# A change to a kernel

A Trainium2 kernel in raw Bass. Each change is traced through the code before it is run; then its result is given, and at the end why.

## The inputs

From the reference program:

~~~python
kernel_name = 'mk_xattn_ffn_d1_seqx_r8_b68cb5'
~~~

The reference program's inputs, by name, type and shape:

~~~text
x: float32 [8, 256, 128]
ctx_1024: float32 [8, 256, 128]
L0_xattn_W_Q: float32 [128, 128]
L0_xattn_W_K: float32 [128, 128]
L0_xattn_W_V: float32 [128, 128]
L0_xattn_W_O: float32 [128, 128]
L0_ffn_Wr: float32 [128, 8]
L0_ffn_br: float32 [8]
L0_ffn_W1: float32 [8, 128, 256]
L0_ffn_b1: float32 [8, 256]
L0_ffn_W2: float32 [8, 256, 128]
L0_ffn_b2: float32 [8, 128]
~~~

## The kernel

This version passes the check below. Parts that the changes do not touch are left out, as marked.

~~~python
from contextlib import ExitStack
import concourse.bass as bass
from concourse import mybir
F32 = mybir.dt.float32
F32R = mybir.dt.float32r
BF16 = mybir.dt.bfloat16
U32 = mybir.dt.uint32
I32 = mybir.dt.int32
ALU = mybir.AluOpType
ACT = mybir.ActivationFunctionType
AX = mybir.AxisListType
# ... lines 12 to 20 stand in the diff
    H, DH = 8, D // 8
    E = br.shape[0]
    HID = 2 * D
    TT = S // P
    NT = B * TT
    HC = HID // P
    PAIRS = H // 2
    UNITS = TT * TT
    HQ = H * P
    BANK = 512
# ... lines 31 to 35 left out
    group_of = {b: g for g, members in enumerate(GROUPS) for b in members}
    region = [len(members) * S for members in GROUPS]
    tiles = [2 * len(members) * TT + E - 1 for members in GROUPS]
    first_tile = [sum(tiles[:g]) for g in range(len(GROUPS))]
    MAXT = -(-max(tiles) // 4) * 4
    BUFS, Y_BUFS, H_BUFS = 6, 6, 3
    with ExitStack() as stack:
        def sb(name, shape, dt=F32):
            return stack.enter_context(nc.sbuf_tensor(name, shape, dt))
        def ps(name, shape, dt=F32):
            return stack.enter_context(nc.psum_tensor(name, shape, dt))
        def sem(name):
            return stack.enter_context(nc.semaphore(name))
        ident = sb("ident", [P, P])
        neg_ident = sb("neg_ident", [P, P], F32R)
# ... lines 51 to 56 stand in the diff
        e_row = [sb(f"e_row{g}", [P, E]) for g in range(len(GROUPS))]
        neg_half = sb("neg_half", [P, 2 * B])
        fill = sb("fill", [P, ROW])
        w_qkvo = sb("w_qkvo", [P, 4, D])
# ... lines 61 to 68 left out
        ln1_neg = sb("ln1_neg", [P, NT])
        ln1_off = sb("ln1_off", [P, NT])
        minus_one = sb("minus_one", [P, NT])
        xn = sb("xn", [P, 3, TT, D])
        xnT = sb("xnT", [P, S])
        q_parts = sb("q_parts", [P, 2, S], F32R)
# ... lines 75 to 81 stand in the diff
        e_sb = sb("e_sb", [P, UNITS, HQ])
        half_sum = sb("half_sum", [P, HQ // 2])
# ... lines 84 to 87 left out
        attn = sb("attn", [P, 2, TT, H, S])
        headsT = sb("headsT", [P, S])
        x1 = sb("x1", [P, NT, D])
        ln2_stats = sb("ln2_stats", [P, TT, 6])
        ln2_mv = sb("ln2_mv", [P, TT, 2])
        ln2_var = sb("ln2_var", [P, TT])
# ... lines 94 to 107 stand in the diff
        pos_f = sb("pos_f", [P, 2, TT])
        pos = sb("pos", [P, 2, NT], U32)
        xg = [nc.dram_tensor(f"xg{g}", (E * region[g], ROW), F32, kind="Internal").ap() for g in range(len(GROUPS))]
        ytok = nc.dram_tensor("ytok", (2 * B * S, D), F32, kind="Internal").ap()
# ... lines 112 to 146 left out
        post_ps = ps("post_ps", [P, BANK])
# ... lines 148 to 160 left out
        k_done, k_hi_made, k_lo_made = sem("k_done"), sem("k_hi_made"), sem("k_lo_made")
        q_spilled, k_spilled, k_spilled2 = sem("q_spilled"), sem("k_spilled"), sem("k_spilled2")
        k_stack_in, q_stack_in = [sem("k_stack_in0"), sem("k_stack_in1")], [sem("q_stack_in0"), sem("q_stack_in1")]
        v_done, v_taken = sem("v_done"), sem("v_taken")
        scores_done, max_made, shifted, exp_made = (
            sem("scores_done"), sem("max_made"), sem("shifted"), sem("exp_made"))
        sum_step = sem("sum_step")
        sum_made = [sem(f"sum_made{u}") for u in range(UNITS)]
# ... lines 169 to 174 stand in the diff
            sem("ln1_off_step"), sem("ln1_off_made"), sem("ln2_off_made"))
        k_low_done, q_low_done = sem("k_low_done"), sem("q_low_done")
        x1T_done, x1T_taken, logits_done, logits_made = (
            sem("x1T_done"), sem("x1T_taken"), sem("logits_done"), sem("logits_made"))
        router_step, chosen_made, rank_done, slot_made, slot_step, pos_made = (
            sem("router_step"), sem("chosen_made"), sem("rank_done"), sem("slot_made"), sem("slot_step"), sem("pos_made"))
        gap_made, count_made, table_step, where_done, where_made = (
            sem("gap_made"), sem("count_made"), sem("table_step"), sem("where_done"), sem("where_made"))
        table_made, dup_step, skip_made = sem("table_made"), sem("dup_step"), sem("skip_made")
        filled = [sem(f"filled{g}") for g in range(len(GROUPS))]
# ... lines 185 to 187 left out
        xg_done, xgT_taken, h_done, relu_made, y_done, ids_made, y_made = (
# ... lines 189 to 193 left out
        def wait(eng, semaphore, n):
            if n > 0:
                eng.wait_ge(semaphore, n)
        def group_end(b):
            return b == GROUPS[group_of[b]][-1]
# ... lines 199 to 201 left out
        def last_of_group(n):
            g, at = group_at(n)
            return first_tile[g] + tiles[g] - 1
        def steps_before(i):
            return sum(FFN_STEPS.get(j, 0) for j in range(i))
# ... lines 207 to 223 stand in the diff
            return h_ps[:, 0:P] if b < EARLY else e_rcp[:, u, :]
        def hidden(n):
            if roomy(n) and n % 2:
# ... lines 227 to 232 left out
        def y_ps(n):
            if roomy(n) and n % 2:
                return score_ps[:, 0, BANK:BANK + P]
            return xy_ps[:, 0:P]
        SLOTS = UNITS * B
        PERIODS = B + 2
        def pool_sums(n):
# ... lines 240 to 246 stand in the diff
        def _(sp):
            def spill_k(b):
                sp.wait_ge(k_hi_made, b + 1)
                sp.wait_ge(k_lo_made, b + 1)
                for part, spilled in enumerate((k_spilled, k_spilled2)):
                    src = k_parts[:, part, :].bitcast(F32).unsqueeze(1).to_broadcast([P, 2, S])
# ... lines 253 to 311 left out
            def copy_rows(b):
                sp.wait_ge(x1n_made, b + 1)
# ... lines 314 to 320 stand in the diff
                        spill_k(b + 2)
                    if u == 2:
                        load_k_stack(b + 2)
# ... lines 324 to 330 stand in the diff
                for m in range(loads_before(n), loads_before(n + 1)):
                    load_tile(m)
# ... lines 333 to 348 left out
            spill_q(1)
            load_k_stack(1)
# ... lines 351 to 357 stand in the diff
            for b in GROUPS[0]:
                load_y(b)
            for n in range(tiles[0] + 8, sum(tiles)):
                load_tile(n)
            for b in GROUPS[0]:
# ... lines 363 to 370 left out
        def _(pe):
# ... lines 372 to 387 left out
            def transpose_xn(b):
# ... lines 389 to 391 left out
                for t in range(TT):
                    mm = nc.tensor.transpose(kv_ps[:, t * P:(t + 1) * P], xn[:, b % 3, t, :], ident[:])
# ... lines 394 to 397 left out
            def project_v(b):
                pe.wait_ge(q_hi_made, max(b + 1, 2))
                pe.wait_ge(q_lo_made, max(b + 1, 2))
                wait(pe, v_taken, b)
                for t in range(TT):
                    mm = nc.tensor.matmul(kv_ps[:, t * P:(t + 1) * P], ctxT[:, b, t * P:(t + 1) * P],
                                          w_qkvo[:, 2, :], start=True, stop=True)
                mm.then_inc(v_done, 1)
            def scores(b, u):
                n, kt, qt = UNITS * b + u, u // TT, u % TT
# ... lines 408 to 411 left out
                for j in range(PAIRS):
                    mm = nc.tensor.matmul(
# ... lines 414 to 417 left out
            def subtract_max(b, u):
                pe.wait_ge(max_made, UNITS * b + u + 1)
                m4 = shift_m[:, u % 2, :].unsqueeze(1).to_broadcast([P, BANK // P, P])
                for half in range(2):
                    mm = nc.tensor.matmul(score_ps[:, u % 2, half * BANK:(half + 1) * BANK], neg_ident[:], m4,
                                          start=False, stop=True, skip_group_check=True)
                mm.then_inc(shifted, 1)
            def head_sum(b, u):
                if not 0 <= b < B or sum_by(b, u) != "pe":
# ... lines 427 to 432 stand in the diff
                mm.then_inc(sum_made[u], 1)
            def attend_values(b):
                pe.wait_ge(attn_made, UNITS * (b + 1))
                pe.wait_ge(v_taken, b + 1)
                wait(pe, slot_made, b)
                if b and group_end(b - 1):
                    pe.wait_ge(count_made, group_of[b - 1] + 1)
                for odd in range(2):
# ... lines 441 to 447 stand in the diff
            def project_out(b):
                pe.wait_ge(heads_taken, b + 1)
                for t in range(TT):
                    mm = nc.tensor.matmul(post_ps[:, t * P:(t + 1) * P], headsT[:, t * P:(t + 1) * P],
                                          w_qkvo[:, 3, :], start=True, stop=True)
                mm.then_inc(wo_done, 1)
            def transpose_x1(b):
                pe.wait_ge(x1_made, b + 1)
                pe.wait_ge(x1n_made, b + 1)
                for t in range(TT):
                    mm = nc.tensor.transpose(post_ps[:, t * P:(t + 1) * P], xrow[:, TT * b + t, 0, 0:D], ident[:])
                mm.then_inc(x1T_done, 1)
            def route(b):
                if b == 0:
                    pe.wait_ge(small_in, 32)
                pe.wait_ge(x1T_taken, b + 1)
                for t in range(TT):
                    mm = nc.tensor.matmul(post_ps[:, t * E:(t + 1) * E], x1T[:, t * P:(t + 1) * P], wr_sb[:],
                                          start=True, stop=True)
                mm.then_inc(logits_done, 1)
            def rank(b):
                g = group_of[b]
                if b == 0:
                    pe.wait_ge(pool_made, 1)
                pe.wait_ge(chosen_made, b + 1)
                at, head = TT * b, TT * GROUPS[g][0]
                nc.tensor.matmul(post_ps[:, 32:32 + TT * E], before[:], chosen[:, at:at + TT, :].rearrange("p t e -> p (t e)"),
                                 start=True, stop=False, skip_group_check=True)
                for t in range(head, at):
                    nc.tensor.matmul(post_ps[:, 32:32 + TT * E], ones[:], chosen[:, t:t + 1, :].to_broadcast([P, TT, E]),
                                     start=False, stop=False, skip_group_check=True)
                nc.tensor.matmul(post_ps[:, 32 + E:32 + 2 * E], ones[:], chosen[:, at, :], start=False, stop=True,
                                 skip_group_check=True).then_inc(rank_done, 1)
                if group_end(b):
                    pe.wait_ge(slot_made, b + 1)
                    for t in range(head, at + TT):
                        mm = nc.tensor.matmul(post_ps[:, 64:64 + E], ones[:], chosen[:, t, :], start=(t == head),
                                              stop=(t == at + TT - 1), skip_group_check=True)
                    mm.then_inc(rank_done, 1)
# ... lines 487 to 509 left out
            def expert_up(n):
                pe.wait_ge(wb_in[n % BUFS], 16 * (n // BUFS + 1))
                pe.wait_ge(xgT_taken, n + 1)
                pe.wait_ge(attn_made, UNITS * EARLY)
                wait(pe, relu_made, n - 1 if roomy(n) and roomy(n - 1) else n)
                for c in range(HC):
                    mm = nc.tensor.matmul(hidden(n)[:, c * P:(c + 1) * P], wb[:, n % BUFS, c * P:(c + 1) * P],
                                          xgT[:, n % 3, :], start=True, stop=True)
                mm.then_inc(h_done, 1)
# ... lines 519 to 525 stand in the diff
                mm.then_inc(y_done, 1)
            def place_table(g):
# ... lines 528 to 530 left out
                for c in range(3):
                    mm = nc.tensor.matmul(table_ps(g)[:, c * MAXT:(c + 1) * MAXT], where_f[:, c:c + 1].to_broadcast([P, P]),
                                          ident[:, 0:MAXT], start=True, stop=True)
                mm.then_inc(where_done, 1)
            def step(k):
                if tile_at(k, 0) is not None:
                    find_experts(tile_at(k, 0))
                    transpose_tile(tile_at(k, 0))
                if tile_at(k, 1) is not None:
                    expert_up(tile_at(k, 1))
                if tile_at(k, 2) is not None:
                    expert_down(tile_at(k, 2))
            def turn(n):
                b, u = divmod(n, UNITS)
                old, done, coming = b - 2, b - 1, b + 2
                if n == TABLE_TURNS[0]:
                    place_table(0)
                elif n == TABLE_TURNS[1]:
                    place_table(1)
                if u == 1:
                    if coming < B:
# ... lines 552 to 566 stand in the diff
                    if coming < B:
                        transpose_xn(coming)
# ... lines 569 to 590 stand in the diff
            project_k(0)
            transpose_xn(0)
# ... lines 593 to 596 left out
            scores(0, 0)
            scores(0, 1)
# ... lines 599 to 605 stand in the diff
        @block.scalar
        def _(act):
            def take(dst, src, done, b, made):
                act.wait_ge(done, b + 1)
                nc.scalar.activation(dst, src, ACT.Copy).then_inc(made, 1)
            def normalise(dst, src, off, rstd, t):
                return nc.scalar.activation(dst, src, ACT.Identity, bias=off[:, t:t + 1], scale=rstd[:, t:t + 1])
            def make_xn(b):
                act.wait_ge(ln1_off_made, 1 if b == 2 else 2)
                wait(act, xnT_done, b - 2)
                for t in range(TT * b, TT * b + TT):
# ... lines 617 to 622 stand in the diff
                op.then_inc(x1n_made, 1)
            def take_k_lo(b):
                act.wait_ge(k_low_done, b - 1)
                nc.scalar.activation(k_parts[:, 1, :], kv_ps[:, 0:S], ACT.Copy).then_inc(k_lo_made, 1)
            def take_q_lo(b):
                act.wait_ge(q_low_done, b - 1)
                nc.scalar.activation(q_parts[:, 1, :], kv_ps[:, 0:S], ACT.Copy).then_inc(q_lo_made, 1)
            def take_k_hi(b):
                wait(act, k_spilled, 16 * b)
                wait(act, k_spilled2, 16 * b)
                take(k_parts[:, 0, :], kv_ps[:, 0:S], k_done, b, k_hi_made)
            def take_xnT(b):
                wait(act, q_done, b)
                take(xnT[:], kv_ps[:, 0:S], xnT_done, b, xnT_taken)
            def take_q_hi(b):
# ... lines 638 to 647 stand in the diff
                act.wait_ge(shifted, n + 1)
                wait(act, attn_made, n - 3)
                nc.scalar.activation(e_sb[:, u, :], score_ps[:, u % 2, :], ACT.Exp, scale=SCALE).then_inc(exp_made, 1)
            def invert_sum(b, u):
# ... lines 652 to 654 left out
                nc.scalar.activation(log_sum[:, u, :], src, ACT.Ln).then_inc(log_made, 1)
# ... lines 656 to 658 left out
            def take_heads(b):
                wait(act, wo_done, b)
                take(headsT[:], post_ps[:, 0:S], av_done, b, heads_taken)
            def take_x1T(b):
                wait(act, logits_done, b)
                take(x1T[:], post_ps[:, 0:S], x1T_done, b, x1T_taken)
# ... lines 665 to 667 left out
            def relu(n):
                act.wait_ge(h_done, n + 1)
                wait(act, y_done, n - H_BUFS + 1)
# ... lines 671 to 674 left out
            def step(k):
                if tile_at(k, 0) is not None:
                    take_xgT(tile_at(k, 0))
# ... lines 678 to 684 stand in the diff
                b, u = divmod(n, UNITS)
# ... lines 686 to 714 stand in the diff
                    if coming < B:
                        take_q_hi(coming)
# ... lines 717 to 723 stand in the diff
            x_rows = x.rearrange("b (t p) d -> p (b t) d", p=P)
            act.dma_start(x_all[:, TT:2 * TT, :], x_rows[:, TT:2 * TT, :]).then_inc(x1_in, 16)
            act.dma_start(ctxT[:, 1, :], ctx_t[1]).then_inc(ctx_in[1], 16)
            act.dma_start(ctxT[:, 2, :], ctx_t[2]).then_inc(ctx_in[2], 16)
            act.dma_start(x_all[:, 2 * TT:NT, :], x_rows[:, 2 * TT:NT, :]).then_inc(x_in, 16)
            act.dma_start(wr_sb[:], wr).then_inc(small_in, 16)
            act.dma_start(br_sb[:], br.unsqueeze(0).to_broadcast([P, E])).then_inc(small_in, 16)
# ... lines 731 to 734 left out
            take_xnT(1)
            take_q_hi(1)
# ... lines 737 to 743 stand in the diff
            for k in range(tiles[0] + 2, sum(tiles) + 4):
                step(k)
        @block.vector
        def _(dve):
# ... lines 748 to 763 left out
            def add_residual(b):
                dve.wait_ge(wo_done, b + 1)
                nc.vector.tensor_tensor(x1[:, TT * b:TT * b + TT, :].rearrange("p t d -> p (t d)"), post_ps[:, 0:S],
                                        x_all[:, TT * b:TT * b + TT, :].rearrange("p t d -> p (t d)"),
                                        ALU.add).then_inc(x1_made, 1)
            def ln2(b):
                dve.wait_ge(x1_made, b + 1)
                for t in range(TT):
                    op = nc.vector.bn_stats(ln2_stats[:, t, :], x1[:, TT * b + t, :])
                op.then_inc(ln2_step, 1)
                dve.wait_ge(ln2_step, 2 * b + 1)
                for t in range(TT):
# ... lines 776 to 782 stand in the diff
                dve.wait_ge(q_hi_made, b + 1)
                nc.vector.tensor_tensor(q_parts[:, 1, :], kv_ps[:, 0:S], q_parts[:, 0, :].bitcast(F32),
                                        ALU.subtract).then_inc(q_lo_made, 1)
            def k_lo(b):
                wait(dve, k_spilled2, 16 * b)
                dve.wait_ge(k_hi_made, b + 1)
                nc.vector.tensor_tensor(k_parts[:, 1, :], kv_ps[:, 0:S], k_parts[:, 0, :].bitcast(F32),
                                        ALU.subtract).then_inc(k_lo_made, 1)
# ... lines 791 to 794 left out
            def head_sum(b, u):
                if sum_by(b, u) != "dve":
                    return
                dve.wait_ge(exp_made, UNITS * b + u + 1)
                nc.vector.tensor_reduce(e_sum[:, u, :], e_sb[:, u, :].rearrange("p (h q) -> p q h", h=H),
                                        AX.X, ALU.add).then_inc(sum_made[u], 1)
            def normalize(b, u):
                kt, qt = u // TT, u % TT
                dve.wait_ge(rcp_made, UNITS * b + u + 1)
                if u == 0:
                    wait(dve, av_done, b - 1)
                nc.vector.tensor_tensor(attn[:, b % 2, kt, :, qt * P:(qt + 1) * P],
                                        e_sb[:, u, :].rearrange("p (h q) -> p h q", h=H),
# ... lines 808 to 840 stand in the diff
                nc.vector.tensor_tensor(slot[:], post_ps[:, 32:32 + TT * E].rearrange("p (t e) -> p t e", e=E),
# ... lines 842 to 852 stand in the diff
                nc.vector.tensor_copy(count[:], post_ps[:, 64:64 + E]).then_inc(count_made, 1)
            def make_table(g):
                steps = iter(range(TABLE_STEPS * g + 1, TABLE_STEPS * (g + 1) + 1))
                def made(op):
                    op.then_inc(table_step, 1)
                    dve.wait_ge(table_step, next(steps))
# ... lines 859 to 889 left out
            def take_table(g):
                dve.wait_ge(where_done, g + 1)
                nc.vector.tensor_copy(where[g][:], table_ps(g)[:, 0:2 * MAXT].rearrange("p (c n) -> p c n", c=2)).then_inc(where_made, 1)
                nc.vector.tensor_scalar(is_dup[:], table_ps(g)[:, 2 * MAXT:3 * MAXT], row_no[:, 0:1], 0.0, ALU.add,
                                        ALU.is_lt).then_inc(dup_step, 1)
                dve.wait_ge(dup_step, g + 1)
                nc.vector.tensor_scalar(skip[g][:], is_dup[:], float(NOWHERE), None, ALU.mult).then_inc(skip_made, 1)
            def give_y(n):
# ... lines 898 to 900 left out
                wait(dve, y_sent[n % Y_BUFS], 16 * (n // Y_BUFS))
                dve.wait_ge(xt_in[n % BUFS], 16 * (n // BUFS + 1))
                nc.vector.tensor_tensor(ids[:, n % Y_BUFS:n % Y_BUFS + 1], xt[:, n % BUFS, D:D + 1].bitcast(U32), skip[g][:, at:at + 1],
                                        ALU.max).then_inc(ids_made, 1)
                dve.wait_ge(y_done, n + 1)
                nc.vector.tensor_tensor(y[:, n % Y_BUFS, :], y_ps(n), wb[:, n % BUFS, B2_AT:B2_AT + D], ALU.add).then_inc(y_made, 1)
            def give_step(k):
                if tile_at(k, 2) is not None:
# ... lines 909 to 914 stand in the diff
                nc.vector.reciprocal(gate1[:, at], gap_exp1[:, at]).then_inc(gate_step, 1)
                dve.wait_ge(gate_step, 2 * g + 2)
                nc.vector.tensor_tensor(gate2[:, at], gate1[:, at], gap_exp[:, at], ALU.mult).then_inc(gates_made, 1)
            def combine(b):
                g = group_of[b]
# ... lines 920 to 935 left out
            def turn(n):
                b, u = divmod(n, UNITS)
                old, done = b - 2, b - 1
                if 0 < n < SLOTS:
# ... lines 940 to 971 stand in the diff
            ln1(0, TT, 0)
# ... lines 973 to 976 left out
            nc.vector.tensor_scalar(neg_ident[:], ident[:], -1.0, None, ALU.mult).then_inc(neg_ident_made, 1)
# ... lines 978 to 981 left out
            nc.vector.memset(v_pad[:], 0.0).then_inc(v_zeroed, 1)
            q_lo(1)
# ... lines 984 to 990 stand in the diff
            make_gates(0)
            make_gates(1)
            for k, n in enumerate(range(tiles[0] + 8, sum(tiles))):
                if k % 2 == 0 and k // 2 < len(GROUPS[0]):
                    combine(GROUPS[0][k // 2])
# ... lines 996 to 999 left out
        def _(pool):
# ... lines 1001 to 1012 left out
            def head_sum(b, u):
                if sum_by(b, u) != "pool":
                    return
                at = 2 * pool_sums(UNITS * b + u)
                pool.wait_ge(exp_made, UNITS * b + u + 1)
                e = e_sb[:, u, :]
                nc.gpsimd.tensor_tensor(half_sum[:], e[:, 0:HQ // 2], e[:, HQ // 2:HQ], ALU.add).then_inc(sum_step, 1)
                pool.wait_ge(sum_step, at + 1)
                nc.gpsimd.tensor_tensor(quarter_sum[:], half_sum[:, 0:HQ // 4], half_sum[:, HQ // 4:HQ // 2],
                                        ALU.add).then_inc(sum_step, 1)
                pool.wait_ge(sum_step, at + 2)
                nc.gpsimd.tensor_tensor(e_sum[:, u, :], quarter_sum[:, 0:P], quarter_sum[:, P:2 * P],
                                        ALU.add).then_inc(sum_made[u], 1)
            def ln2_end(b):
                pool.wait_ge(ln2_var_made, b + 1)
                wait(pool, x1n_made, b)
                nc.gpsimd.tensor_tensor(ln2_rstd[:], ln2_var[:], neg_half[:, 0:TT], ALU.pow).then_inc(ln2_rstd_made, 1)
# ... lines 1030 to 1045 stand in the diff
            def send_y(n):
                pool.wait_ge(ids_made, n + 1)
                pool.wait_ge(y_made, n + 1)
                nc.gpsimd.indirect_dma_start(
                    ytok, bass.IndirectOffsetOnAxis(ap=ids[:, n % Y_BUFS:n % Y_BUFS + 1], axis=0), y[:, n % Y_BUFS, :], None,
                    bounds_check=2 * B * S - 1, oob_is_err=False).then_inc(y_sent[n % Y_BUFS], 16)
            def send_step(k):
                if tile_at(k, 2) is not None:
# ... lines 1054 to 1070 stand in the diff
            nc.gpsimd.memset(ident[:], 0.0).then_inc(ident_zeroed, 1)
            pool.wait_ge(ident_zeroed, 1)
            nc.gpsimd.affine_select(out=ident[:], in_=ident[:], compare_op=ALU.not_equal, fill=1.0, base=0,
                                    pattern=[[-1, P]], channel_multiplier=1).then_inc(ident_made, 1)
# ... lines 1075 to 1082 left out
            nc.gpsimd.affine_select(out=before[:], in_=ones[:], compare_op=ALU.is_gt, fill=0.0, base=0,
                                    pattern=[[1, P]], channel_multiplier=-1).then_inc(const_step, 1)
            nc.gpsimd.affine_select(out=tri[:], in_=tri[:], compare_op=ALU.is_ge, fill=0.0, base=0,
                                    pattern=[[1, E], [-1, E]], channel_multiplier=0).then_inc(const_step, 1)
            nc.gpsimd.iota(fill[:, D:D + 1].bitcast(I32), pattern=[[0, 1]], base=NOWHERE,
                           channel_multiplier=1).then_inc(const_step, 1)
            ln1_rest(2 * TT, 3 * TT, 2)
            ln1_rest(3 * TT, NT, 3)
            for n in range(2 * B):
                c, b = n // B, n % B
                op = nc.gpsimd.iota(xrow[:, TT * b:TT * b + TT, c, D].bitcast(I32), pattern=[[P, TT]],
                                    base=c * B * S + b * S, channel_multiplier=1)
# ... lines 1095 to 1100 stand in the diff
                nc.gpsimd.iota(e_row[g][:], pattern=[[region[g], E]], base=0, channel_multiplier=0,
                               allow_small_or_imprecise_dtypes=True)
# ... lines 1103 to 1109 stand in the diff
def kernel(x, ctx_1024, L0_xattn_W_Q, L0_xattn_W_K, L0_xattn_W_V, L0_xattn_W_O, L0_ffn_Wr, L0_ffn_br,
           L0_ffn_W1, L0_ffn_b1, L0_ffn_W2, L0_ffn_b2):
# ... lines 1112 to 1114 left out
    E, HID = L0_ffn_b1.shape
# ... lines 1116 to 1141 left out
~~~

## The check

Each version is built for the chip and then run in the instruction-level simulator with its race detector on. The run must end, and the outputs must be finite and agree with the reference within bounds. A version can fail by a data race, a semaphore race, a deadlock, NaN or inf, wrong values, a read of memory that it has not written, or a refusal by the build. The simulator fills memory that was never written with NaN and refuses most reads of bytes that still belong to an earlier tile. The race detector takes semaphore waits and drains, with what follows from them, as order. Queue order serves between TensorE's matmuls and transposes, except in the row-tile case below; on another engine it does not order a compute instruction's write after an earlier compute instruction's read, whatever the distance. It also counts as data races, when nothing orders them, two engines on one PSUM bank and 32-partition quadrant, reads included; two matmuls from different row tiles of one tiling mode into one bank and quadrant; and two Pool instructions in which different Q7 cores both read or both write the same 16 partitions, the cores being counted from each operand's start partition. A wait on an engine's compute instruction covers its earlier compute instructions. Most reads of SBUF or PSUM bytes last written under another tensor's name are refused, padding included.

## Change 1, to the kernel above

~~~diff
--- before.py
+++ after.py
@@ -12,9 +12,10 @@
 P = 128
 EPS = 1e-5
 GROUPS = ((0, 1, 2, 3), (4, 5, 6, 7))
-FFN_STEPS = {26: 2, 27: 2, 28: 2, 29: 2, 30: 2, 31: 2, 32: 2, 33: 2, 34: 1, 35: 1, 36: 2, 37: 2, 38: 2, 39: 1}
+FFN_STEPS = {27: 2, 29: 2, 31: 3, 32: 1, 33: 2, 34: 2, 35: 2, 36: 1, 37: 1, 38: 2, 39: 1, 40: 6}
 EARLY = 6
-HEAD_SUMS = (("pe", "pool", "pe", "pool"),) * EARLY + (("pool", "dve", "pool", "dve"),) * 2
+HEAD_SUMS = (("pool", "pe", "pool", "pe"),) * 8
+LATE_NORM = 5
 NOWHERE = 1 << 16
 def build(nc, x, ctx_t, w_attn, wr, br, w_experts, w2_experts, out):
     B, S, D = x.shape
@@ -51,6 +52,7 @@
         before = sb("before", [P, P], BF16)
         ones = sb("ones", [P, P], BF16)
         iota8 = sb("iota8", [P, E])
+        iota8_u = sb("iota8_u", [P, E], U32)
         row_no = sb("row_no", [P, 1])
         tri = sb("tri", [P, E, E])
         at_k = sb("at_k", [P, E])
@@ -75,7 +77,7 @@
         k_parts = sb("k_parts", [P, 2, S], F32R)
         k_stack = sb("k_stack", [P, 2, PAIRS, S], F32R)
         q_stack = sb("q_stack", [P, 2, PAIRS, 2, S], F32R)
-        v_pad = sb("v_pad", [P, 3, TT, H, 32])
+        v_pad = sb("v_pad", [P, 4, TT, H, 32])
         q_scratch = nc.dram_tensor("q_scratch", (2, P, 2, S), F32, kind="Internal").ap()
         k_scratch = nc.dram_tensor("k_scratch", (2, 2, P, 2, S), F32, kind="Internal").ap()
         shift_m = sb("shift_m", [P, 2, P], F32R)
@@ -94,14 +96,14 @@
         ln2_rstd = sb("ln2_rstd", [P, TT])
         ln2_neg = sb("ln2_neg", [P, TT])
         ln2_off = sb("ln2_off", [P, TT])
+        ln2_log = sb("ln2_log", [P, TT])
         xrow = sb("xrow", [P, NT, 2, ROW])
         x1T = sb("x1T", [P, S])
         logits = sb("logits", [P, TT, E])
-        top8 = sb("top8", [P, TT, 8])
+        top8 = sb("top8", [P, NT, 8])
         top8_at = sb("top8_at", [P, TT, 8], U32)
-        top2_at = sb("top2_at", [P, 2, TT])
         gap = sb("gap", [P, NT])
-        onehot = sb("onehot", [P, 2, TT, E])
+        onehot = sb("onehot", [P, 2, TT, E], BF16)
         chosen = sb("chosen", [P, NT, E], BF16)
         slot = sb("slot", [P, TT, E])
         slot_of = sb("slot_of", [P, 2, TT, E])
@@ -169,6 +171,7 @@
         log_made, rcp_made, attn_made = sem("log_made"), sem("rcp_made"), sem("attn_made")
         av_done, heads_taken, wo_done, x1_made = (
             sem("av_done"), sem("heads_taken"), sem("wo_done"), sem("x1_made"))
+        ln2_log_made = sem("ln2_log_made")
         ln2_step, ln2_var_made, ln2_neg_made, ln2_rstd_made, x1n_made, xrow_made = (
             sem("ln2_step"), sem("ln2_var_made"), sem("ln2_neg_made"), sem("ln2_rstd_made"), sem("x1n_made"), sem("xrow_made"))
         ln1_off_step, ln1_off_made, ln2_off_made = (
@@ -207,17 +210,19 @@
         def steps_in(i):
             return range(steps_before(i), steps_before(i + 1))
         FREE = tiles[0]
-        assert steps_before(UNITS * (B + 2)) == tiles[0] + 2
+        assert sum(FFN_STEPS.values()) == tiles[0] + 2
         def tile_at(step, lag):
             g = 0 if step < tiles[0] + 2 else 1
             at = step - lag - (tiles[0] + 2) * g
             return first_tile[g] + at if 0 <= at < tiles[g] else None
         def roomy(n):
             return n >= FREE
-        def mid_step(i):
-            return steps_in(i)[0:1]
-        def late_steps(i):
-            return steps_in(i)[1:]
+        def slot_of_step(k):
+            return next(i for i in sorted(FFN_STEPS) if k in steps_in(i))
+        def downs_before(i):
+            return max(0, min(tiles[0], steps_before(i) - 2))
+        def last_pe_sum(i):
+            return max(m for m in range(min(i, SLOTS)) if sum_by(m // UNITS, m % UNITS) == "pe")
         def sum_by(b, u):
             return HEAD_SUMS[b][u]
         def rcp_at(b, u):
@@ -240,7 +245,8 @@
             return sum(1 for k in range(n) if sum_by(k // UNITS, k % UNITS) == "pool")
         def table_ps(g):
             return kv_ps if g == 0 else post_ps
-        TABLE_TURNS = (UNITS * (GROUPS[0][-1] + 3), UNITS * (GROUPS[1][-1] + 2) + 3)
+        TURNS = UNITS * PERIODS + 2
+        TABLE_TURNS = (UNITS * (GROUPS[0][-1] + 3) + 2, UNITS * (GROUPS[1][-1] + 3))
         FIRST_LOADS = min(FFN_STEPS) - 1
         block = stack.enter_context(nc.Block())
         @block.sync
@@ -314,7 +320,7 @@
                 sp.dma_start(xrow[:, TT * b:TT * b + TT, 1, 0:D], xrow[:, TT * b:TT * b + TT, 0, 0:D]).then_inc(xrow_made, 16)
             def turn(n):
                 b, u = divmod(n, UNITS)
-                if u == 1 and 0 <= b - 2 < B:
+                if u == 2 and 0 <= b - 2 < B:
                     copy_rows(b - 2)
                 if b + 2 < B:
                     if u == 1:
@@ -324,7 +330,7 @@
                     if u == 3:
                         spill_q(b + 2)
                         load_q_stack(b + 2)
-                if n == UNITS:
+                if n == 2 * UNITS:
                     load_weights()
                 elif n == 3 * UNITS:
                     prefill(1)
@@ -351,7 +357,7 @@
             load_q_stack(1)
             sp.dma_start(ctxT[:, 3:B, :], ctx_t[3:B].rearrange("b d s -> d b s")).then_inc(ctx_rest_in, 16)
             prefill(0)
-            for n in range(UNITS * PERIODS + 1):
+            for n in range(TURNS):
                 turn(n)
             for n in range(tiles[0], tiles[0] + 8):
                 load_tile(n)
@@ -427,6 +433,7 @@
                     return
                 pe.wait_ge(exp_made, UNITS * b + u + 1)
                 wait(pe, log_made, UNITS * b + u - 1)
+                wait(pe, y_made, downs_before(UNITS * b + u + 1))
                 for h in range(H):
                     mm = nc.tensor.matmul(xy_ps[:, 0:P], ident[:], e_sb[:, u, h * P:(h + 1) * P],
                                           start=(h == 0), stop=(h == H - 1))
@@ -441,7 +448,7 @@
                     for kt in range(TT):
                         for g in range(PAIRS):
                             h = 2 * g + odd
-                            mm = nc.tensor.matmul(post_ps[32 * g:32 * g + 32, 0:S], v_pad[:, b % 3, kt, h, :],
+                            mm = nc.tensor.matmul(post_ps[32 * g:32 * g + 32, 0:S], v_pad[:, b % 4, kt, h, :],
                                                   attn[:, b % 2, kt, h, :], start=(odd == 0 and kt == 0),
                                                   stop=(odd == 1 and kt == TT - 1))
                 mm.then_inc(av_done, 1)
@@ -519,7 +526,8 @@
             def expert_down(n):
                 pe.wait_ge(relu_made, n + 1)
                 wait(pe, y_made, n - 1 if roomy(n) and roomy(n - 1) else n)
-                pe.wait_ge(log_made, UNITS * EARLY)
+                if not roomy(n):
+                    pe.wait_ge(log_made, last_pe_sum(slot_of_step(n + 2)) + 1)
                 for c in range(HC):
                     mm = nc.tensor.matmul(y_ps(n), hT[:, n % H_BUFS, c, :], weights(n, c),
                                           start=(c == 0), stop=(c == HC - 1))
@@ -552,15 +560,17 @@
                         low_k(coming)
                 elif u == 2:
                     if 0 <= old < B:
-                        rank(old)
+                        transpose_x1(old)
                 elif u == 3:
                     if coming < B:
                         low_q(coming)
+                    if 0 <= old < B:
+                        rank(old)
                 if n < SLOTS:
                     subtract_max(b, u)
                 if u == 0:
                     if 0 <= old < B:
-                        transpose_x1(old)
+                        project_out(old)
                     if coming < B:
                         project_k(coming)
                 elif u == 1:
@@ -569,22 +579,18 @@
                 elif u == 2:
                     if coming < B:
                         project_q(coming)
+                    if 0 <= old < B:
+                        route(old)
+                else:
+                    if coming < B:
+                        project_v(coming)
                     if 0 <= done < B:
                         attend_values(done)
-                else:
-                    if 0 <= done < B:
-                        project_out(done)
-                    if coming < B:
-                        project_v(coming)
                 if 0 < n <= SLOTS:
                     head_sum((n - 1) // UNITS, (n - 1) % UNITS)
-                for k in mid_step(n):
-                    step(k)
                 if n + 2 < SLOTS:
                     scores((n + 2) // UNITS, (n + 2) % UNITS)
-                if u == 0 and 0 <= old < B:
-                    route(old)
-                for k in late_steps(n):
+                for k in steps_in(n):
                     step(k)
             pe.wait_ge(ident_made, 1)
             pe.wait_ge(wq_in, 16)
@@ -599,7 +605,7 @@
             project_v(0)
             project_v(1)
             pe.wait_ge(neg_ident_made, 1)
-            for n in range(UNITS * PERIODS + 1):
+            for n in range(TURNS):
                 turn(n)
             for k in range(tiles[0] + 2, sum(tiles) + 4):
                 step(k)
@@ -617,6 +623,12 @@
                     op = normalise(xn[:, b % 3, t - TT * b, :], x_all[:, t, :], ln1_off, ln1_rstd, t)
                 op.then_inc(xn_made, 1)
             def make_x1n(b):
+                if b >= LATE_NORM:
+                    act.wait_ge(ln2_var_made, b + 1)
+                    nc.scalar.activation(ln2_log[:], ln2_var[:], ACT.Ln).then_inc(ln2_log_made, 1)
+                    act.wait_ge(ln2_log_made, b + 1 - LATE_NORM)
+                    nc.scalar.activation(ln2_rstd[:], ln2_log[:], ACT.Exp, scale=-0.5).then_inc(ln2_rstd_made, 1)
+                    return
                 act.wait_ge(ln2_off_made, b + 1)
                 for t in range(TT):
                     op = normalise(xrow[:, TT * b + t, 0, 0:D], x1[:, TT * b + t, :], ln2_off, ln2_rstd, t)
@@ -638,10 +650,10 @@
                 wait(act, q_spilled, 16 * b)
                 take(q_parts[:, 0, :], kv_ps[:, 0:S], q_done, b, q_hi_made)
             def take_v(b):
-                wait(act, av_done, b - 2)
+                wait(act, av_done, b - 3)
                 if b == 0:
                     act.wait_ge(v_zeroed, 1)
-                dst = v_pad[:, b % 3].rearrange("p k (j o) (a d) -> p (k j) (o a) d", o=2, d=DH)[:, :, 0:4:3, :]
+                dst = v_pad[:, b % 4].rearrange("p k (j o) (a d) -> p (k j) (o a) d", o=2, d=DH)[:, :, 0:4:3, :]
                 take(dst, kv_ps[:, 0:S].rearrange("p (n o d) -> p n o d", o=2, d=DH), v_done, b, v_taken)
             def exponentiate(b, u):
                 n = UNITS * b + u
@@ -678,7 +690,7 @@
                 if tile_at(k, 1) is not None:
                     relu(tile_at(k, 1))
             def gates_exp(g):
-                act.wait_ge(gap_made, GROUPS[g][-1] + 1)
+                act.wait_ge(gap_made, g + 1)
                 at = slice(TT * GROUPS[g][0], TT * GROUPS[g][-1] + TT)
                 nc.scalar.activation(gap_exp[:, at], gap[:, at], ACT.Exp).then_inc(gap_exp_made, 1)
             def turn(n):
@@ -686,29 +698,30 @@
                 old, done, coming = b - 2, b - 1, b + 2
                 if u == 0:
                     if 0 <= old < B:
-                        make_x1n(old)
+                        take_heads(old)
                 elif u == 1:
                     if coming < B:
                         take_k_lo(coming)
+                elif u == 2:
+                    if 0 <= old < B:
+                        take_x1T(old)
                 elif u == 3:
-                    if 0 <= done < B:
-                        take_heads(done)
                     if coming < B:
                         take_q_lo(coming)
                 if n < SLOTS:
                     exponentiate(b, u)
-                if u == 0 and 0 <= old < B:
-                    take_x1T(old)
                 if 2 <= n < SLOTS + 2:
                     invert_sum((n - 2) // UNITS, (n - 2) % UNITS)
-                for k in mid_step(n):
-                    step(k)
                 if u == 0:
                     if coming < B:
                         take_k_hi(coming)
                     if b + 3 < B:
                         make_xn(b + 3)
+                    if LATE_NORM <= old < B:
+                        make_x1n(old)
                 elif u == 1:
+                    if 0 <= old < LATE_NORM:
+                        make_x1n(old)
                     if coming < B:
                         take_xnT(coming)
                 elif u == 2:
@@ -717,7 +730,7 @@
                 else:
                     if coming < B:
                         take_v(coming)
-                for k in late_steps(n):
+                for k in steps_in(n):
                     step(k)
             act.dma_start(w_qkvo[:], w_attn).then_inc(wq_in, 16)
             nc.scalar.preload_act_table_set("natural_log_exp_and_others")
@@ -737,7 +750,7 @@
             make_xn(2)
             take_v(0)
             take_v(1)
-            for n in range(UNITS * PERIODS + 1):
+            for n in range(TURNS):
                 turn(n)
             gates_exp(0)
             gates_exp(1)
@@ -776,7 +789,7 @@
                     op = nc.vector.bn_aggr(ln2_mv[:, t, :], ln2_stats[:, t, :])
                 op.then_inc(ln2_step, 1)
                 dve.wait_ge(ln2_step, 2 * b + 2)
-                wait(dve, ln2_off_made, b)
+                wait(dve, x1n_made, b)
                 nc.vector.tensor_scalar(ln2_var[:], ln2_mv[:, :, 1], EPS, None, ALU.add).then_inc(ln2_var_made, 1)
                 nc.vector.tensor_scalar(ln2_neg[:], ln2_mv[:, :, 0], -1.0, None, ALU.mult).then_inc(ln2_neg_made, 1)
             def q_lo(b):
@@ -808,33 +821,33 @@
                                         rcp_at(b, u).unsqueeze(1).to_broadcast([P, H, P]),
                                         ALU.mult).then_inc(attn_made, 1)
             def choose_experts(b):
-                at = 5 * b
                 if b == 0:
                     dve.wait_ge(small_in, 32)
                     dve.wait_ge(pool_made, 1)
+                at, here = 3 * b, slice(TT * b, TT * b + TT)
                 dve.wait_ge(logits_done, b + 1)
                 nc.vector.tensor_tensor(logits[:], post_ps[:, 0:TT * E].rearrange("p (t e) -> p t e", e=E),
                                         br_sb[:].unsqueeze(1).to_broadcast([P, TT, E]), ALU.add).then_inc(logits_made, 1)
                 dve.wait_ge(logits_made, b + 1)
                 for t in range(TT):
-                    op = nc.vector.max(top8[:, t, :], logits[:, t, :])
+                    op = nc.vector.max(top8[:, TT * b + t, :], logits[:, t, :])
                 op.then_inc(router_step, 1)
                 dve.wait_ge(router_step, at + 1)
                 for t in range(TT):
-                    op = nc.vector.max_index(top8_at[:, t, :], top8[:, t, :], logits[:, t, :])
+                    op = nc.vector.max_index(top8_at[:, t, :], top8[:, TT * b + t, :], logits[:, t, :])
                 op.then_inc(router_step, 1)
-                nc.vector.tensor_tensor(gap[:, TT * b:TT * b + TT], top8[:, :, 1], top8[:, :, 0],
-                                        ALU.subtract).then_inc(gap_made, 1)
                 dve.wait_ge(router_step, at + 2)
-                nc.vector.tensor_copy(top2_at[:], top8_at[:, :, 0:2].rearrange("p t c -> p c t")).then_inc(router_step, 1)
+                nc.vector.tensor_tensor(onehot[:], iota8_u[:].unsqueeze(1).unsqueeze(1).to_broadcast([P, 2, TT, E]),
+                                        top8_at[:, :, 0:2].rearrange("p t c -> p c t").unsqueeze(3).to_broadcast([P, 2, TT, E]),
+                                        ALU.is_equal).then_inc(router_step, 1)
                 dve.wait_ge(router_step, at + 3)
-                for c in range(2):
-                    nc.vector.tensor_tensor(onehot[:, c], iota8[:].unsqueeze(1).to_broadcast([P, TT, E]),
-                                            top2_at[:, c, :].unsqueeze(2).to_broadcast([P, TT, E]),
-                                            ALU.is_equal).then_inc(router_step, 1)
-                dve.wait_ge(router_step, at + 5)
-                nc.vector.tensor_tensor(chosen[:, TT * b:TT * b + TT, :], onehot[:, 0], onehot[:, 1],
-                                        ALU.add).then_inc(chosen_made, 1)
+                nc.vector.tensor_tensor(chosen[:, here, :], onehot[:, 0], onehot[:, 1], ALU.add).then_inc(chosen_made, 1)
+            def make_x1n(b):
+                dve.wait_ge(ln2_rstd_made, b + 1)
+                for t in range(TT):
+                    op = nc.vector.tensor_scalar(xrow[:, TT * b + t, 0, 0:D], x1[:, TT * b + t, :], ln2_mv[:, t, 0:1],
+                                                 ln2_rstd[:, t:t + 1], ALU.subtract, ALU.mult)
+                op.then_inc(x1n_made, 1)
             def take_rank(b):
                 g = group_of[b]
                 dve.wait_ge(rank_done, b + 1 + sum(1 for c in range(b) if group_end(c)))
@@ -842,11 +855,11 @@
                                         e_row[g][:].unsqueeze(1).to_broadcast([P, TT, E]), ALU.add).then_inc(slot_made, 1)
             def place_rows(b):
                 dve.wait_ge(slot_made, b + 1)
-                for c in range(2):
-                    nc.vector.tensor_tensor(slot_of[:, c], onehot[:, c], slot[:], ALU.mult).then_inc(slot_step, 1)
-                dve.wait_ge(slot_step, 3 * b + 2)
+                nc.vector.tensor_tensor(slot_of[:], onehot[:], slot[:].unsqueeze(1).to_broadcast([P, 2, TT, E]),
+                                        ALU.mult).then_inc(slot_step, 1)
+                dve.wait_ge(slot_step, 2 * b + 1)
                 nc.vector.tensor_reduce(pos_f[:], slot_of[:], AX.X, ALU.add).then_inc(slot_step, 1)
-                dve.wait_ge(slot_step, 3 * b + 3)
+                dve.wait_ge(slot_step, 2 * b + 2)
                 nc.vector.tensor_copy(pos[:, :, TT * b:TT * b + TT], pos_f[:]).then_inc(pos_made, 1)
             def take_count(g):
                 dve.wait_ge(rank_done, GROUPS[g][-1] + 1 + g + 1)
@@ -909,6 +922,7 @@
                     give_y(tile_at(k, 2))
             def make_gates(g):
                 at = slice(TT * GROUPS[g][0], TT * GROUPS[g][-1] + TT)
+                nc.vector.tensor_tensor(gap[:, at], top8[:, at, 1], top8[:, at, 0], ALU.subtract).then_inc(gap_made, 1)
                 dve.wait_ge(gap_exp_made, g + 1)
                 nc.vector.tensor_scalar(gap_exp1[:, at], gap_exp[:, at], 1.0, None, ALU.add).then_inc(gate_step, 1)
                 dve.wait_ge(gate_step, 2 * g + 1)
@@ -940,32 +954,31 @@
                     head_max(b, u)
                 if n == 1:
                     ln1(3 * TT, NT, 3)
-                if 0 < n <= SLOTS:
-                    head_sum((n - 1) // UNITS, (n - 1) % UNITS)
-                for k in late_steps(n - 1):
+                if u == 3 and 0 <= old < B:
+                    take_rank(old)
+                elif n == TABLE_TURNS[0]:
+                    take_table(0)
+                elif n == TABLE_TURNS[1]:
+                    take_table(1)
+                for k in steps_in(n - 1):
                     give_step(k)
                 if 3 <= n < SLOTS + 3:
                     normalize((n - 3) // UNITS, (n - 3) % UNITS)
-                if u == 1 and 0 <= old < B:
+                if u == 0 and 0 <= old < B:
+                    add_residual(old)
+                    ln2(old)
+                if u == 1 and LATE_NORM <= old < B:
+                    make_x1n(old)
+                if n == TABLE_TURNS[0] - 1:
+                    make_table(0)
+                if u == 2 and 0 <= old < B:
                     choose_experts(old)
-                if u == 2 and 0 <= old < B:
-                    take_rank(old)
+                if u == 3 and 0 <= old < B:
                     place_rows(old)
                     if group_end(old):
                         take_count(group_of[old])
                     if old == GROUPS[1][-1]:
                         make_table(1)
-                if u == 3 and 0 <= done < B:
-                    add_residual(done)
-                    ln2(done)
-                if n == TABLE_TURNS[0] - 1:
-                    make_table(0)
-                elif n == TABLE_TURNS[0]:
-                    take_table(0)
-                elif n == TABLE_TURNS[1]:
-                    take_table(1)
-                for k in mid_step(n):
-                    give_step(k)
             TABLE_STEPS = 14
             nc.vector.memset(q_stack[:, 0].bitcast(F32), 0.0).then_inc(q_zeroed[0], 1)
             dve.wait_ge(x0_in, 16)
@@ -984,7 +997,7 @@
             dve.wait_ge(x_in, 16)
             ln1(2 * TT, 3 * TT, 2)
             head_max(0, 0)
-            for n in range(UNITS * PERIODS + 1):
+            for n in range(TURNS):
                 turn(n)
             for n in range(tiles[0], tiles[0] + 8):
                 give_y(n)
@@ -1030,16 +1043,14 @@
                 pool.wait_ge(ln2_rstd_made, b + 1)
                 pool.wait_ge(ln2_neg_made, b + 1)
                 nc.gpsimd.tensor_tensor(ln2_off[:], ln2_neg[:], ln2_rstd[:], ALU.mult).then_inc(ln2_off_made, 1)
-            def send_rows(b, t):
+            def send_rows(b):
                 g = group_of[b]
-                if t == 0:
-                    if b == GROUPS[g][0]:
-                        pool.wait_ge(filled[g], 16)
-                    pool.wait_ge(pos_made, b + 1)
-                    pool.wait_ge(x1n_made, b + 1)
-                    pool.wait_ge(xrow_made, 16 * (b + 1))
-                at = TT * b + t
-                for c in range(2):
+                if b == GROUPS[g][0]:
+                    pool.wait_ge(filled[g], 16)
+                pool.wait_ge(pos_made, b + 1)
+                pool.wait_ge(x1n_made, b + 1)
+                pool.wait_ge(xrow_made, 16 * (b + 1))
+                for at, c in [(t, c) for t in range(TT * b, TT * b + TT) for c in range(2)]:
                     nc.gpsimd.indirect_dma_start(
                         xg[g], bass.IndirectOffsetOnAxis(ap=pos[:, c, at:at + 1], axis=0), xrow[:, at, c, :], None,
                     ).then_inc(sent[g], 16)
@@ -1054,17 +1065,13 @@
                     send_y(tile_at(k, 2))
             def turn(n):
                 b, u = divmod(n, UNITS)
-                if u == 0 and 0 <= b - 2 < B:
+                if u == 0 and 0 <= b - 3 < B:
+                    send_rows(b - 3)
+                if u == 1 and 0 <= b - 2 < LATE_NORM:
                     ln2_end(b - 2)
                 if 0 < n <= SLOTS:
                     head_sum((n - 1) // UNITS, (n - 1) % UNITS)
-                if u == 3 and 0 <= b - 2 < B:
-                    send_rows(b - 2, 0)
-                if u == 0 and 0 <= b - 3 < B:
-                    send_rows(b - 3, 1)
-                for k in late_steps(n - 1):
-                    send_step(k)
-                for k in mid_step(n):
+                for k in steps_in(n - 1):
                     send_step(k)
             nc.gpsimd.memset(neg_half[:], -0.5).then_inc(neg_half_made, 1)
             nc.gpsimd.memset(minus_one[:], -1.0).then_inc(neg_half_made, 1)
@@ -1095,6 +1102,7 @@
             op.then_inc(ids_placed, 1)
             nc.gpsimd.iota(iota8[:], pattern=[[1, E]], base=0, channel_multiplier=0,
                            allow_small_or_imprecise_dtypes=True)
+            nc.gpsimd.iota(iota8_u[:].bitcast(I32), pattern=[[1, E]], base=0, channel_multiplier=0)
             nc.gpsimd.iota(at_k[:], pattern=[[P, E]], base=0, channel_multiplier=0,
                            allow_small_or_imprecise_dtypes=True)
             for g in range(len(GROUPS)):
@@ -1103,7 +1111,7 @@
             nc.gpsimd.iota(row_no[:], pattern=[[0, 1]], base=0, channel_multiplier=1,
                            allow_small_or_imprecise_dtypes=True).then_inc(pool_made, 1)
             pool.wait_ge(ids_placed, 1)
-            for n in range(UNITS * PERIODS + 1):
+            for n in range(TURNS):
                 turn(n)
             for n in range(tiles[0], sum(tiles)):
                 send_y(n)
~~~

### Trace

1. The hunks in order.
 - Constants: `FFN_STEPS`, `HEAD_SUMS` (all `("pool", "pe", "pool", "pe")`), `LATE_NORM = 5`.
 - Tensors: `iota8_u` U32; `v_pad` 3 to 4 deep; `ln2_log`; `top8` widened to NT; `top2_at` dropped; `onehot` BF16.
 - Semaphore `ln2_log_made`.
 - Helpers `slot_of_step`, `downs_before`, `last_pe_sum`; `TURNS`, `TABLE_TURNS`.
 - SP: `copy_rows` at u 2, `load_weights` at n 8.
 - PE: `head_sum` waits `y_made` (`xy_ps`); `attend_values` uses `b % 4`; `expert_down` has a new `log_made` wait; the `post_ps` jobs are reordered.
 - ACT: late `make_x1n` computes Ln/Exp into `ln2_rstd`; `take_v` waits `b - 3`; `gates_exp` waits `g + 1`; turn reordered.
 - DVE: `ln2` waits `x1n_made`; `choose_experts` has 3 router steps and no `gap`; new `make_x1n`; `place_rows` merged; `make_gates` writes `gap`; turn reordered.
 - Pool: `send_rows` merged, `ln2_end` limited, `iota8_u` iota.

2. Step counts. B=8, TT=2, UNITS=4. `tiles` is 2*4*2+E-1, which is 23 for E=8. The new sum is 2+2+3+1+2+2+2+1+1+2+1+6 = 25 = 23+2, so the assert holds. TURNS = 42 and the last step turn is 40, so DVE and Pool, which use `steps_in(n - 1)`, finish at turn 41. `TABLE_TURNS` = (26, 40). `make_table(0)` runs at 25, after `take_count` at 23; `make_table(1)` runs at 39. Step 0 is at turn 27, after `take_table(0)`.

3. Does a PE sum in `xy_ps[:, 0:P]` overwrite an expert output? Slots 27, 29 and 31 are summed in turns 28, 30 and 32, with `downs_before` = 0, 2 and 5. Steps before those turns number 2, 4 and 7, so the downs issued number 0, 2 and 5: exact. DVE gives those y values in the same turn from steps of the turn before; this closes.

4. Does `expert_down` wait on a log that can never come? In turn 32 the step is 7, tile 5. `last_pe_sum(32)` = 31, so it needs `log_made >= 32`, which comes from ACT turn 33. Before that ACT must finish turn 32: `take_xgT(7)` and `relu(6)`, fed by the transpose and `expert_up(6)`, both issued before `expert_down(5)`. `make_x1n(6)` needs `ln2_var_made` 7, fed by `project_out(6)` early in PE turn 32. `invert_sum(31)` needs `head_sum(31)`, also issued before the step. No cycle here. In turns 27, 29 and 31 the required logs are slots 25, 27 and 29, which ACT inverts in the same turn before its steps.

5. `post_ps` for one block: `attend_values` (u 3), `project_out` (u 0, after `heads_taken`), `transpose_x1` (u 2, after `x1_made`, DVE's read of the bank), `route` (after `x1T_taken`), `rank` (u 3, after `chosen_made`, hence after the logits read), then the next `attend_values`, after `slot_made >= b` and, past a group end, `count_made`. Each reader is waited for before another write, so the bank hand-over holds.

6. Late norm, b=5. DVE's `ln2(5)` passes `wait(dve, x1n_made, b)` at 5, from ACT's `make_x1n(4)`. ACT then waits `ln2_var_made` 6, runs Ln, waits `ln2_log_made` 1, and runs Exp into `ln2_rstd`. DVE waits `ln2_rstd_made` 6 in turn 29. For b=6, `ln2_mv` is rewritten after a wait on `ln2_step` from a later DVE `bn_stats`, which covers the earlier reads. `ln2_rstd` is rewritten after `ln2_var_made` 7, which follows `x1n_made` 6. Ln and Exp share the preloaded set; the Trainium skill (ScalarE activation LUTs) lists both in it.

7. Router operands. `router_step` gains 3 per block, matching `at = 3 * b`. `slot_step` gains 2, matching `2 * b + 1` and `2 * b + 2`. `onehot` is reread in `place_rows` before the later `slot_step` waits, so the next block's write is ordered. `iota8_u` is written ahead of the Pool `row_no` iota that raises `pool_made`, and DVE waits on that. 0 and 1 are exact in BF16. `v_pad` slot (b+2)%4 was last read by block b-2; `take_v(b + 2)` waits `av_done >= b - 1`, which covers it.

8. `gap_made`. The increment in `choose_experts` is removed. It now stands only in `make_gates`: `nc.vector.tensor_tensor(gap[:, at], ...).then_inc(gap_made, 1)`. The old waits of 4 and 8 equal the eight removed increments, so the count leaves no sign of another one. ACT now waits `act.wait_ge(gap_made, g + 1)`. Where does each side stand in its stream?
 - ACT, after its turns: `gates_exp(0)`, `gates_exp(1)`, then `for k in range(tiles[0] + 2, sum(tiles) + 4): step(k)`.
 - DVE, after its turns: `for n in range(tiles[0], tiles[0] + 8): give_y(n)`, and only then `make_gates(0)`, `make_gates(1)`.

9. Is tile 23 perhaps finished within the turns? The turns cover steps 0 to 24. `tile_at(24, 1)` gives at = 23, not below 23, so None. Tile 23 is `tile_at(25, 0)`; its `relu` is `tile_at(26, 1)`, in ACT's loop after both `gates_exp` calls. On DVE, `give_y(23)` has `dve.wait_ge(y_done, n + 1)`, that is 24. Group 0 supplies 23. The 24th comes from `expert_down(23)`, which has `pe.wait_ge(relu_made, n + 1)` = 24.

10. The cycle: ACT in `gates_exp(0)` waits for `gap_made` 1. DVE would raise it in `make_gates(0)` but stops in `give_y(23)` on `y_done` 24. PE stops in `expert_down(23)`, if not earlier, on `relu_made` 24. ACT would raise that at step 26, behind `gates_exp(0)`. Before the change, `gap_made` reached 8 during the turns, so ACT passed. No schedule breaks the cycle, since each engine issues in order.

11. Remaining place: Pool's `send_rows(b - 3)` at u 0 reaches b=10, n=40, within TURNS, so rows of block 7 are sent. The left-out `transpose_tile` lines hide which bank receives the transposed rows; nothing printed shows a conflict with the later PE sums.

12. The schedule, norm and router edits hold as printed. The move of `gap` into `make_gates` closes a wait loop among ACT, DVE and PE after the turns, certain on every run. The forecast is a deadlock, with DVE at `give_y(23)` and ACT at `gates_exp(0)`.

Verdict before the run: it deadlocks (chance of passing: 3 in 100).

### Result

The version deadlocked.

~~~text
DeadlockException: Deadlock detected!
simulate(): machine quiescent with 7 timeline(s) still parked — deadlock:
  Core 0: PE waits for DVE, DVE waits for PE.
  Core 0: PE is stuck at I-2848 (EventSemaphore, just before kernel.py:532): y_made (Sem209) is 8 and must be >= 9. DVE I-5438 (TensorTensor, kernel.py:919) would add 1, but comes 3 instructions after I-5433, where DVE is stuck; 37 more instructions would add to it.
  Core 0: DVE is stuck at I-5433 (TensorTensor, kernel.py:854): rank_done (Sem174) is 7 and must be >= 8. PE I-2867 (Matmult, kernel.py:486) would add 1, but comes 10 instructions after I-2848, where PE is stuck; 2 more instructions would add to it.
  Core 0: ACT is stuck at I-4683 (Activation, kernel.py:616): xg_done (Sem203) is 12 and must be >= 13. PE I-2927 (Matmult, kernel.py:503) would add 1, but comes 38 instructions after I-2848, where PE is stuck; 33 more instructions would add to it.
  Core 0: SP is stuck at I-6386 (FusedRegOps, just before kernel.py:301): y_made (Sem209) is 8 and must be >= 9. DVE I-5438 (TensorTensor, kernel.py:919) would add 1, but comes 3 instructions after I-5433, where DVE is stuck; 37 more instructions would add to it.
  Core 0: PL is stuck at I-6091 (EventSemaphore, just before kernel.py:1060): ids_made (Sem208) is 8 and must be >= 9. DVE I-5436 (TensorTensor, kernel.py:916) would add 1, but comes 2 instructions after I-5433, where DVE is stuck; 37 more instructions would add to it.
~~~

## Trying a fix

PE waits in `expert_down(9)`, step 11, for `y_made` 9. That step and step 10, which holds tile 8, both lie in PE turn 34. DVE gives `give_y(8)` in turn 35 through `steps_in(n - 1)`, but the new turn order puts `take_rank(6)` first: its `rank_done` 8 (6+1+1) comes from `rank(6)` in PE turn 35, behind the stuck step. The same pair recurs with steps 16 and 17 in turn 38 and `take_rank(7)` in turn 39. The repair here gives the earlier turn's outputs before awaiting the rank; moving `take_rank` keeps `FFN_STEPS`. The ACT, SP and Pool lines only follow. Trace step 10 names another wait loop, not reached yet: `gates_exp(0)` needs `gap_made` from `make_gates(0)`, which stands behind `give_y(23)`. Putting both `make_gates` calls first removes it.

~~~diff
--- before.py
+++ after.py
@@ -955,7 +955,5 @@
                 if n == 1:
                     ln1(3 * TT, NT, 3)
-                if u == 3 and 0 <= old < B:
-                    take_rank(old)
-                elif n == TABLE_TURNS[0]:
+                if n == TABLE_TURNS[0]:
                     take_table(0)
                 elif n == TABLE_TURNS[1]:
@@ -963,4 +961,6 @@
                 for k in steps_in(n - 1):
                     give_step(k)
+                if u == 3 and 0 <= old < B:
+                    take_rank(old)
                 if 3 <= n < SLOTS + 3:
                     normalize((n - 3) // UNITS, (n - 3) % UNITS)
@@ -1000,8 +1000,8 @@
             for n in range(TURNS):
                 turn(n)
+            make_gates(0)
+            make_gates(1)
             for n in range(tiles[0], tiles[0] + 8):
                 give_y(n)
-            make_gates(0)
-            make_gates(1)
             for k, n in enumerate(range(tiles[0] + 8, sum(tiles))):
                 if k % 2 == 0 and k // 2 < len(GROUPS[0]):
~~~

In turns 35 and 39 DVE now needs only `y_done` from PE's previous turn before it awaits the rank, and `attend_values` still gets `slot_made` in its own turn. After the turns `gap_made` rises before `give_y(23)`, and ACT needs nothing later from DVE to reach `gates_exp`. No count or space changes. The risk is what the deadlock hid: SP's left-out load order against `copy_rows`, or a bank shared with the late PE sums. Chance of passing: 77 in 100.

The patched version passed the check.

The run confirms that both deadlocks are gone and nothing hidden shows, in the simulator and not on a chip. It cures the fault. The `make_gates` move was not tested alone. The patch adds order: `take_rank` now follows up to two gives, and `give_y(23)` follows ACT's `gap_exp_made`. The forecast's "needs only `y_done` from PE's previous turn" is false: `give_y` also waits for `y_sent` and `xt_in`. Part of `give_y` and the body of `load_tile` are left out, so that these waits close no loop rests on the run.

## Why change 1 failed

The deciding rule comes from the code: each engine takes its waits in its own issue order, so a release that a consumer's current turn needs must not stand behind a wait on that consumer's next turn. Before the change the `late_steps(n - 1)` gives stood ahead of `take_rank`, and `choose_experts` raised `gap_made` during the turns. A chip would hang too: unsatisfiable semaphore waits are the first cause that the Trainium skill (Debugging Trainium Hangs) lists.

The trace in hindsight. The forecast of a deadlock was right, but by a wrong cause. Steps 8 to 10 found the `gap_made` cycle, which the code supports but no run shows, as turn 35 blocks first; the patched version lacks it.
Step 12, "The schedule, norm and router edits hold as printed", is false, as the order of `take_rank(6)` and `give_y(8)` shows. Its "DVE at `give_y(23)` and ACT at `gates_exp(0)`" is false too: DVE stopped in `take_rank(6)`, ACT on `xg_done` 12 of 13.
Step 4, "In turns 27, 29 and 31 the required logs are slots 25, 27 and 29", is false for turn 27: steps 0 and 1 issue no `expert_down`.
The message supports 23 tiles a group: 8+1+37 = 46 gives. Step 11 left `transpose_tile` open.

To carry over. When a change reorders per-turn work or packs two steps on a single output buffer into a slot, walk the turn of each engine that releases something and check that no wait on the waiting engine's later work stands ahead of the release that the waiting engine needs to get there. Do the same for work moved behind the turns.
